# A change to a kernel

A Trainium2 kernel in Tile. Each change is traced through the code before it is run; then its result is given, and at the end why.

## The inputs

From the reference program:

~~~python
kernel_name = 'mk_gnn_preln_d1_gnn_r8_49c34e'
_drawn_inputs = setup_inputs
def setup_inputs(seed: int=0):
    np.random.seed(seed)
    _w = jnp.asarray
    def _rec_inputs():
        import jax
        import jax.numpy as jnp
        _gk = jax.random.key(seed)
        x = -0.000202 + 1 * jax.random.normal(jax.random.fold_in(_gk, 1), (12500, 128), jnp.float32)
        _s = jax.random.randint(jax.random.fold_in(_gk, 2), (200000,), 0, 12500, jnp.int32)
        _d = jax.random.randint(jax.random.fold_in(_gk, 3), (200000,), 0, 12500, jnp.int32)
        _loop = jnp.arange(12500, dtype=jnp.int32)
        src = jnp.concatenate([_s, _d, _loop])
        dst = jnp.concatenate([_d, _s, _loop])
        _o = jnp.argsort(dst, stable=True)
        src = src[_o]
        dst = dst[_o]
        edge_attr_64 = 0.000155561 + 1.00019 * jax.random.normal(jax.random.fold_in(_gk, 11), (412500, 64), jnp.float32)
        return (x, src, dst, edge_attr_64)
    x, src, dst, edge_attr_64 = _rec_inputs()
    def _L0_gnn_setup():
        import jax, jax.numpy as jnp
        import numpy as np
        N_NODES, N_EDGES = (6250, 75000)
        NODE_DIM, EDGE_DIM = (128, 64)
        H, HD = (4, 32)
        key = jax.random.key(seed)
        k = jax.random.split(key, 6)
        node_features = jax.random.normal(k[0], (N_NODES, NODE_DIM), jnp.float32)
        edge_indices = jax.random.randint(k[1], (2, N_EDGES), 0, N_NODES, jnp.int32)
        edge_features = jax.random.normal(k[2], (N_EDGES, EDGE_DIM), jnp.float32)
        W_node = jax.random.normal(k[3], (H * HD, NODE_DIM), jnp.float32) / np.sqrt(NODE_DIM).astype(np.float32)
        W_edge = jax.random.normal(k[4], (H * HD, EDGE_DIM), jnp.float32) / np.sqrt(EDGE_DIM).astype(np.float32)
        a = jax.random.normal(k[5], (H, 3 * HD), jnp.float32)
        return {'node_features': node_features, 'edge_indices': edge_indices, 'edge_features': edge_features, 'W_node': W_node, 'W_edge': W_edge, 'a': a}
    _L0_gnn_all = _L0_gnn_setup()
    _L0_gnn_in = {k: v for k, v in _L0_gnn_all.items() if k in ('W_node', 'W_edge', 'a')}
    del _L0_gnn_all
    return {'x': x, 'src': src, 'dst': dst, 'edge_attr_64': edge_attr_64, 'L0_gnn_W_node': _L0_gnn_in['W_node'], 'L0_gnn_W_edge': _L0_gnn_in['W_edge'], 'L0_gnn_a': _L0_gnn_in['a']}
def setup_inputs(seed=0):
    import zlib
    import numpy as np
    out = dict(_drawn_inputs(seed))
    spreads = {}
    factors = {}
    for name, (base, spread) in spreads.items():
        noise = np.random.default_rng([zlib.crc32(name.encode()), seed]).standard_normal(out[name].shape)
        drawn = base * np.exp(spread * noise) if base else spread * noise
        out[name] = jnp.asarray(drawn.astype(out[name].dtype))
    for name, factor in factors.items():
        out[name] = (out[name] * factor).astype(out[name].dtype)
    return out
~~~

## The kernel

This version passes the check below. Parts that the changes do not touch are left out, as marked.

~~~python
from contextlib import ExitStack
import concourse.bass as bass
import concourse.tile as tile
from concourse import mybir
from concourse.bass import ds
from concourse.masks import make_identity
from concourse._compat import with_exitstack
F32 = mybir.dt.float32
BF16 = mybir.dt.bfloat16
I32 = mybir.dt.int32
U8 = mybir.dt.uint8
AF = mybir.ActivationFunctionType
OP = mybir.AluOpType
AX = mybir.AxisListType
ENG = mybir.EngineType
P = 128
N = 12500
D = 128
E = 412500
K = 64
H = 4
HD = D // H
T = 7
CE = T * P
CT = 2 * T
NCH = -(-E // CE)
LAST = -(-(E - (NCH - 1) * CE) // P)
SB = 4
CB = 2 * SB - 1
NBT = -(-NCH // CB)
ALONE = 4
NSC = -(-(NCH + CB) // 2)
NC2 = NSC * 2
HALF = 4 * P
MB = 2
MC = MB * CB
W = 32
G = 4
RING = 3
AHEAD = 4
EARLY = 5
NB = -(-N // P)
NQ = NB * (P // W)
GB = 7
XB = 9
LOOSE = 2
RAW = (T * CB, 2 * XB)
XS = 3
R = 2 * SB * H
NQT = P // R
AW = HD + 3
HB = HD + 1
EROW = H * AW
ROW = EROW + H
SPLIT = 2 * AW
RUN = (G - 1) * ROW + SPLIT
BUF = max(CE, MC * 2 * AW, CB * H * AW)
BANKS = 2
BIG = 2.0**100
ROWSEMS = 8
WIDE = ROW * 4
NODE = H * 4
LEVELS = 5
RINGS = 8192
RL = 32
SPROWS = 112
FRONT = 64
ACTROWS = 80
EVERY = 2
EPS = 1e-5
def tiles_of(c):
    return 0 if c >= NCH else T if c < NCH - 1 else LAST
def rows_of(c, t):
    return min(P, E - c * CE - t * P)
def chunk_of(b):
    return min(b * CB, NCH)
def by_row(b):
    return (2 if b % EVERY == 0 and b < NBT - 1 else 1) if LOOSE < b < NBT else 0
def merges():
    pairs = [(b, b + MB - 1) for b in range(0, NBT - ALONE, MB)]
    return pairs + [(b, b) for b in range(len(pairs) * MB, NBT)]
def merge_of(b):
    return next((i, j) for i, j in merges() if i <= b <= j)
def chunks_of(first, last):
    return chunk_of(last + 1) - chunk_of(first)
def parts():
    got, b0 = [], 0
    for n in [GB] * (NB // GB - 1) + [GB // 2, GB - GB // 2]:
        last = (b0 + n) * P + 2 * W
        b = next((b for _, b in merges() if chunk_of(b + 1) * CE * N >= last * E), NBT - 1)
        got.append((b0, n, b if b0 + n < NB else NBT - 1))
        b0 += n
    return got
def groups_of(n):
    if n <= 4:
        return [(0, n, 0)]
    return [(0, 4, 0), (n - 4, 4, n - 4)]
# ... lines 98 to 110 left out
):
    nc = tc.nc
    NG = -(-NC2 // P)
    const = ctx.enter_context(tc.tile_pool(name="const", bufs=1))
    dram = ctx.enter_context(tc.tile_pool(name="dram", bufs=1, space=bass.MemoryType.DRAM))
    padded = dram.tile([NB * P + 1, ROW], F32, name="table")
    table = padded[:NB * P, :]
    table_b = padded.bitcast(U8).rearrange("n c -> (n c)")
    near = dram.tile([NB * P, H], F32, name="near")
    near_b = near.bitcast(U8).rearrange("n c -> (n c)")
    pens = dram.tile([NC2, CE + 1], F32, name="pens")
    ident = const.tile([P, P], F32, name="ident")
    make_identity(nc, ident)
    rsame = const.tile([P, W], F32, name="rsame")
    tsel = const.tile([P, P // W], F32, name="tsel")
    riota = const.tile([P, W], F32, name="riota")
    nc.gpsimd.iota(riota, pattern=[[1, W]], base=0, channel_multiplier=0,
                   allow_small_or_imprecise_dtypes=True)
    eps = const.tile([P, 1], F32, name="eps")
    nc.gpsimd.memset(eps, EPS)
    rcol = const.tile([P, 1], F32, name="rcol")
    pid_c = const.tile([P, 1], I32, name="pid_c")
    nc.gpsimd.iota(pid_c, pattern=[[0, 1]], base=0, channel_multiplier=1)
    floor = const.tile([P, NC2], F32, name="floor")
    acc = const.tile([P, NQ, AW], F32, name="acc")
    spared = [0]
    def spare(n):
        spared[0] += n
        return acc.rearrange("p q d -> p (q d)")[:, spared[0] - n:spared[0]]
    lastm = const.tile([P, NC2, 2], F32, name="lastm")
    new = const.tile([P, NC2], F32, name="new")
    shared = const.tile([P, NC2], I32, name="shared")
    q0 = shared[0:1, :]
    row_at = shared[P // 2:P // 2 + NBT - 2, :2 * P]
    least_b = const.tile([1, NC2], I32, name="least_b")
    wa3 = const.tile([P, SB, R], F32, name="wa3")
    ext = const.tile([P, NG, 2], F32, name="ext")
    base = const.tile([1, NC2], F32, name="base")
    bad = const.tile([1, NC2], F32, name="bad")
    left_row = bad[:, :NSC]
    logits = const.tile([P, T, R], F32, name="logits")
    nc.gpsimd.memset(logits, 0.0)
    pen_sb = const.tile([R, CE + 1], F32, name="pen_sb")
    nc.gpsimd.memset(pen_sb, 0.0)
    total = const.tile([1, 1], I32, name="total")
    lw = const.tile([P, CB, W * H], F32, name="lw")
    power = const.tile([P, LEVELS], I32, name="power")
    for k in range(LEVELS):
        nc.vector.memset(power[:, k:k + 1], W >> (k + 1))
    gate = const.tile([P, 1], F32, name="gate")
    carry_m = const.tile([P, 1], F32, name="carry_m")
    nc.gpsimd.memset(carry_m, 0.0)
    carry = const.tile([P, AW - 1], F32, name="carry")
    nc.gpsimd.memset(carry, 0.0)
    near_sems = [tc.alloc_semaphore(f"near{k}") for k in range(2)]
    near_done = [0, 0]
    late_sems, late_done = [tc.alloc_semaphore("late")], [0]
    row_sems = [tc.alloc_semaphore(f"rows{k}") for k in range(ROWSEMS)]
    row_done = [0] * ROWSEMS
    lone_sems = [tc.alloc_semaphore(f"lone{k}") for k in range(ROWSEMS)]
    lone_done = [0] * ROWSEMS
    indices = ctx.enter_context(tc.tile_pool(name="indices", bufs=AHEAD))
    opening = ctx.enter_context(tc.tile_pool(name="ring0", bufs=1))
    second = ctx.enter_context(tc.tile_pool(name="ring1", bufs=1))
    def index(b):
        t = indices.tile([P, CB, 2, T], I32, name="ends")
        nc.sync.dma_start(t.rearrange("p q w t -> p (q w t)"), ends[:, chunk_of(b) * 2 * T:(chunk_of(b) + CB) * 2 * T])
        return t
    with (
        tc.manual_schedule(),
        tc.tile_pool(name="prep3", bufs=2) as p3,
        tc.tile_pool(name="prep1", bufs=1) as p1,
        tc.tile_pool(name="prep2", bufs=2) as p2,
        tc.tile_pool(name="prep_ps1", bufs=1, space=bass.MemoryType.PSUM) as pp1,
        tc.tile_pool(name="prep_ps", bufs=2, space=bass.MemoryType.PSUM) as pps,
    ):
        early = [index(b) for b in range(2)]
        raw = [opening.tile([P, T * CB, ROW], F32, name="hs"), second.tile([P, T * CB, ROW], F32, name="hs")]
# ... lines 189 to 194 left out
        wn = p1.tile([P, D], F32, name="wn")
        nc.scalar.dma_start(wn, w_node)
        we = p1.tile([P, 2, K], F32, name="we")
        for s in range(2):
            nc.scalar.dma_start(we[:, s, :], w_edge)
        ac = p1.tile([P, 3], F32, name="ac")
        nc.scalar.dma_start(ac, a_col)
        first = p1.tile([P, 1], F32, name="first")
        nc.scalar.activation(first, eps, AF.Sqrt)
        pid = p1.tile([P, 1], I32, name="pid")
        nc.vector.tensor_copy(pid, pid_c)
        pr = p1.tile([P, 2], I32, name="pr")
        nc.vector.tensor_scalar(pr[:, 0:1], pid, W - 1, None, op0=OP.bitwise_and)
        nc.vector.tensor_scalar(pr[:, 1:2], pid, 5, None, op0=OP.arith_shift_right)
        prf = p1.tile([P, 2], F32, name="prf")
# ... lines 210 to 217 left out
        tn = p1.tile([P, NB, H], F32, name="tn")
        loaded = []
        def load_extents():
            for g in range(NG):
                n = min(P, NC2 - g * P)
                dch = p3.tile([P, XB, D], F32, name="xg", bufs=5).rearrange("p b d -> p (b d)")[:, :CE].bitcast(I32)
                nc.sync.dma_start(dch[:n, :], dstc[g * P:g * P + n, :])
                loaded.append(dch)
        def lines():
            t = p3.tile([P, XB, D], F32, name="xg", bufs=5).rearrange("p b d -> p (b d)")
            return t[:, :NC2], t[:, NC2:2 * NC2]
        def extent(g):
            n = min(P, NC2 - g * P)
            dch = loaded[g]
            pen = p3.tile([P, XB, ROW], F32, name="rows").rearrange("p b d -> p (b d)")[:, :CE + 1]
            rise = p3.tile([P, XB, D], F32, name="xg", bufs=5).rearrange("p b d -> p (b d)")[:, :CE - 1].bitcast(I32)
            nc.vector.memset(pen[:, ::CE], -BIG)
            nc.vector.tensor_tensor(rise[:n, :], dch[:n, 1:], dch[:n, :CE - 1], op=OP.subtract)
            nc.vector.tensor_scalar(pen[:n, 1:CE], rise[:n, :], 0.0, -BIG, op0=OP.not_equal, op1=OP.mult)
            nc.sync.dma_start(pens[g * P:g * P + n, :], pen[:n, :])
            nc.vector.tensor_reduce(ext[:n, g, 0:1], dch[:n, :], AX.X, OP.min)
            nc.vector.tensor_reduce(ext[:n, g, 1:2], rise[:n, :], AX.X, OP.min)
# ... lines 240 to 243 left out
        def load_rows(b0, n):
# ... lines 245 to 249 left out
            else:
                full = min(n, (N - b0 * P) // P)
                s.x = p3.tile([P, XB, D], F32, name="xg", bufs=5)
# ... lines 253 to 258 left out
            s.stats = p2.tile([P, XB, 2, 3], F32, name="stats", bufs=5)
# ... lines 260 to 265 left out
        def measure(u):
            s = u.s
            for i in range(u.i0, u.i0 + u.m):
                nc.vector.bn_stats(s.stats[:, i, :, :].rearrange("p a b -> p (a b)"), s.x[:, i, :])
            if u is not s.units[-1]:
                return
            n = s.n
            tot = p2.tile([P, XB, 2], F32, name="tot", bufs=5)
            nc.vector.tensor_tensor(tot[:, :n, :], s.stats[:, :n, 0, 1:], s.stats[:, :n, 1, 1:], op=OP.add)
            dif = p2.tile([P, XB], F32, name="dif", bufs=5)
# ... lines 276 to 280 left out
        def root(s):
            n = s.n
            s.rstd = p2.tile([P, XB], F32, name="rstd", bufs=5)
            nc.scalar.activation(s.rstd[:, :n], s.var, AF.Sqrt, bias=eps, scale=1.0 / D)
            rooted.append(s)
        def deviate(s):
            n = s.n
            nc.vector.reciprocal(s.rstd[:, :n], s.rstd[:, :n])
            s.shift = p2.tile([P, XB], F32, name="shift", bufs=5)
            nc.vector.scalar_tensor_tensor(s.shift[:, :n], s.mean2, -0.5, s.rstd[:, :n], op0=OP.mult, op1=OP.mult)
        def normalize(u):
            s = u.s
            u.hn = p2.tile([P, XS, D], F32, name="hn", bufs=3)
            for i in range(u.m):
                k = slice(u.i0 + i, u.i0 + i + 1)
                if i == XS - 1 and u.i0 < 2 * XS:
                    nc.vector.tensor_scalar(u.hn[:, i, :], s.x[:, k, :].rearrange("p b d -> p (b d)"),
                                            s.rstd[:, k], s.shift[:, k], op0=OP.mult, op1=OP.add)
                else:
                    nc.scalar.activation(u.hn[:, i, :], s.x[:, k, :].rearrange("p b d -> p (b d)"), AF.Identity,
                                         scale=s.rstd[:, k], bias=s.shift[:, k])
        def turn(u):
            pt = pps.tile([P, XS, P], F32, name="pt")
            for i in range(u.m):
                nc.tensor.transpose(pt[:, i, :], u.hn[:, i, :], ident)
            u.pt = pt
        def keep_turned(u):
            u.hT = p2.tile([P, XS, P], F32, name="hT", bufs=3)
            nc.vector.tensor_scalar(u.hT[:, :u.m, :], u.pt[:, :u.m, :], 0.0, None, op0=OP.max)
        def project(u):
            u.ph = pps.tile([P, XS, ROW], F32, name="ph")
            for i in range(u.m):
                nc.tensor.matmul(u.ph[:, i, :], u.hT[:, i, :], wall, start=True, stop=True)
        def keep_rows(u):
            s = u.s
            if u is s.units[0] and not s.raw:
                s.rows = p3.tile([P, XB, ROW], F32, name="rows")
            rows = s.rows[:, u.i0:u.i0 + u.m, :]
            nc.scalar.copy(rows, u.ph[:, :u.m, :])
            nc.vector.memset(rows[:, :, :EROW].rearrange("p b (h k) -> p b h k", h=H)[:, :, :, HD:HD + 2], 1.0)
            return s if u is s.units[-1] and not s.raw else None
        def write(s):
            nc.scalar.dma_start(table[s.b0 * P:(s.b0 + s.n) * P, :].rearrange("(b p) c -> p b c", p=P),
                                s.rows[:, :s.n, :])
            nc.vector.tensor_copy(tn[:, s.b0:s.b0 + s.n, :], s.rows[:, :s.n, EROW:])
        def keep_near():
            pn = pp1.tile([NB, H, P], F32, name="pn")
            for h in range(H):
                nc.tensor.transpose(pn[:, h, :], tn[:, :, h], ident)
            turned = p1.tile([NB, P, H], F32, name="turned")
            nc.scalar.copy(turned.rearrange("b p h -> b h p"), pn)
            nc.sync.dma_start(near.rearrange("(b p) h -> b (p h)", p=P), turned.rearrange("b p h -> b (p h)"))
# ... lines 333 to 336 left out
        def load_next():
            if len(groups) < len(sizes):
                s = load_rows(starts[len(groups)], sizes[len(groups)])
                groups.append(s)
                units.extend(s.units)
# ... lines 342 to 352 left out
        a_diag = p1.tile([P, 3, H], F32, name="a_diag")
        nc.vector.tensor_tensor(a_diag, ac[:, :, None].to_broadcast([P, 3, H]),
                                tsel[:, None, :].to_broadcast([P, 3, H]), op=OP.mult)
        pw = pp1.tile([P, D], F32, name="pw")
# ... lines 357 to 359 left out
        pa = pp1.tile([P, 2 * H], F32, name="pw")
# ... lines 361 to 363 left out
        def edge_matrix():
            pe = pp1.tile([P, H], F32, name="pw")
            nc.tensor.matmul(pe, we.rearrange("p s k -> p (s k)"), a_diag[:, 2, :], start=True, stop=True)
            for s in range(2):
                for j in range(SB - s):
                    at = (2 * j + s) * H
                    nc.vector.tensor_copy(wa3[s * K:(s + 1) * K, j, at:at + H], pe[s * K:(s + 1) * K, :])
        def chunk_ranges():
# ... lines 372 to 375 left out
            pb = [pp1.tile([P, NC2], F32, name=f"pb{k}") for k in range(2)]
# ... lines 377 to 422 left out
        while k < len(units):
# ... lines 424 to 435 left out
            if k + 2 < len(units):
                turn(units[k + 2])
                u = units[k + 2]
                if u is u.s.units[-1]:
                    load_next()
            full = keep_rows(units[k]) if 0 <= k else None
            for _ in range(1 if k < whole - 4 else 3):
                if done < min(k + ahead + 1, len(units)) and (done < whole or k >= whole - 4):
                    measure(units[done])
                    done += 1
# ... lines 446 to 459 left out
    work = stack.enter_context(tc.tile_pool(name="work", bufs=1))
    rings = [opening, second, stack.enter_context(tc.tile_pool(name="ring2", bufs=1))]
    ps = stack.enter_context(tc.tile_pool(name="ps", bufs=1, space=bass.MemoryType.PSUM))
    bank = ps.tile([P, T * R + W + GB * 4 + MC * 2 + (LEVELS - 1) * T * CB], F32, name="exr")
# ... lines 464 to 468 left out
    z_ps = ps.tile([2 * R, CE], F32, name="z")
    nc.scalar.copy(rows_ps, riota)
    hot = work.tile([P, T, CB, W], F32, name="hot")
    away = work.tile([P, CB * T], I32, name="away")
    odd = work.tile([P, CB * T], I32, name="odd")
    pick = work.tile([P, T, CB, W * H // 2], F32, name="pick")
    class Batch:
        pass
    def load(s):
        c0 = s.c0
        s.eft = work.tile([P, SB, CE], F32, name="eft")
        full = CB // 2
        nc.sync.dma_start(s.eft[:, :full, :], ef[c0 * K:c0 * K + full * P, :].rearrange("(j p) e -> p j e", p=P))
        nc.sync.dma_start(s.eft[:K, full, :], ef[c0 * K + full * P:(c0 + CB) * K, :])
    def load_near(s):
        _, at = nc.values_load_multi_w_load_instructions(
            least_b[0:1, s.c0:s.c0 + s.chunks], engines=[ENG.SP], min_val=0, max_val=(NB * P - W) * NODE,
            skip_runtime_bounds_check_because="a dst is at most N, and N + W at most NB * P")
        for i, v in enumerate(at):
            by_itself(nc.sync.dma_start(
                lw[:, i, :].bitcast(U8),
                near_b[ds(v, W * NODE)].rearrange("(o c) -> o c", o=1).to_broadcast([P, W * NODE])),
                f"near{s.b}", near_sems, near_done, s.b % 2)
    def spread(s):
        landed(nc.scalar, f"near{s.b}", near_sems, near_done, s.b % 2, lw[:, :, :])
        n = W * H // 2
        nc.scalar.copy(pick[:, :, :s.chunks, :], lw[:, None, :s.chunks, :n].to_broadcast([P, T, s.chunks, n]))
    def choose(s):
# ... lines 497 to 502 left out
        for k in range(LEVELS):
            n = W * H >> (k + 1)
            bit = (bits_ps[:, k, :] if k < LEVELS - 1 else odd).rearrange("p (q t) -> p t q", t=T)[:, :, :s.chunks]
            if k:
                more = pick[:, :, :s.chunks, n:2 * n]
            else:
                more = lw[:, None, :s.chunks, n:].to_broadcast([P, T, s.chunks, n])
            nc.vector.copy_predicated(pick[:, :, :s.chunks, :n], bit[:, :, :, None].to_broadcast([P, T, s.chunks, n]), more)
    def open_rows(s):
        s.hs = raw[s.b] if s.b < 2 else rings[s.b % RING].tile([P, T * CB, ROW], F32, name="hs")
        s.left = P * by_row(s.b)
    def clear_rows(s):
        s.tiles = []
        for t in range(T):
            for q in range(s.chunks):
                if t >= tiles_of(s.c0 + q) or rows_of(s.c0 + q, t) < P:
                    nc.vector.memset(s.hs[:, t * CB + q, :], 0.0)
                if t < tiles_of(s.c0 + q) and t * CB + q >= (RAW[s.b] if s.b < 2 else by_row(s.b)):
                    s.tiles.append((t, q))
    def gather(s, behind=None):
        if behind is not None:
            hold = nc.gpsimd.memset(gate, 0.0)
            tc.add_manual_dep(hold.ins, behind.ins.name,
                              mybir.DependencyInfo(mybir.DependencyClass.Sync, mybir.DependencyReason.DATA))
        for t, q in s.tiles:
            n = rows_of(s.c0 + q, t)
            load = nc.gpsimd.indirect_dma_start(
                out=s.hs[:n, t * CB + q, :], out_offset=None, in_=table[:, :],
                in_offset=bass.IndirectOffsetOnAxis(ap=s.ends[:n, q, 0, t:t + 1], axis=0))
            if s.b == NBT - 1 and t >= EARLY:
                by_itself(load, "late", late_sems, late_done, 0)
            else:
                by_itself(load, f"rows{s.b}", row_sems, row_done, s.b % ROWSEMS)
    def by_itself(load, group, sems, done, k):
        load.then_inc(sems[k], 16)
        done[k] += 16
        tc.add_to_no_dep_group(group, load.ins)
        tc.no_tile_sem_insts.add(load.ins.name)
    def row_by_row(s, engine, kind, n):
        last = s.left
        s.left = max(0, last - n)
        some = last - s.left
        while last > s.left:
            first = max(s.left, last - RL, (last - 1) // P * P)
            _, at = nc.values_load_multi_w_load_instructions(
                row_at[s.b - 2:s.b - 1, first:last], engines=[kind], min_val=0, max_val=(NB * P - 1) * WIDE,
                skip_runtime_bounds_check_because="a src is below N, and N at most NB * P")
            for i, v in enumerate(at, first):
                by_itself(engine.dma_start(s.hs[i % P:i % P + 1, i // P, :].bitcast(U8),
                                           table_b[ds(v, WIDE)].rearrange("(o c) -> o c", o=1)),
                          f"lone{s.b}", lone_sems, lone_done, s.b % ROWSEMS)
            last = first
        return n - some
    def landed(engine, group, sems, done, k, *what):
        wait = engine.wait_ge(sems[k], done[k], synchronizes=[engine.lower_ap(w) for w in what])
        tc.declare_no_dep(wait.ins, group=group, reason="the semaphore counts these loads")
        tc.declare_fence(wait.ins, group=group)
    def load_pen(s):
        s.pen = pen_sb
        rows = pens[s.c0:s.c0 + CB, :]
        nc.sync.dma_start(s.pen[:CB * H, :], rows[:, None, :].to_broadcast([CB, H, CE + 1]))
    def own_half(s, product):
        tc.add_to_no_dep_group(f"z{s.b}", product.ins)
        return product
    def on_half(s, step):
        tc.declare_no_dep(step.ins, group=f"z{s.b + 1}", reason="the next batch has the other 32 partitions")
        tc.add_manual_dep(step.ins, s.made.ins.name, mybir.DependencyInfo(mybir.DependencyClass.Sync, mybir.DependencyReason.DATA))
    def begin(s):
        s.z = z_ps[s.b % 2 * R:(s.b % 2 + 1) * R, :]
        for part in (slice(0, HALF), slice(HALF, CE)):
            for j in range(SB):
                n = P if 2 * j + 1 < CB else K
                s.made = own_half(s, nc.tensor.matmul(s.z[:, part], wa3[:n, j, :], s.eft[:n, j, part],
                                                      start=(j == 0), stop=(j == SB - 1)))
    def mark(s):
        s.hot = hot
        if s.b == NBT - 1:
            s.hot = work.tile([P, SB, CE], F32, name="eft").rearrange("p j e -> p (j e)")[
                :, :T * CB * W].rearrange("p (t q r) -> p t q r", q=CB, r=W)
        dk = work.tile([P, CB * T], I32, name="dk")
        dst = s.ends[:, :, 1, :]
        nc.vector.tensor_scalar(dk.rearrange("p (q t) -> p q t", t=T), dst, W - 1, None, op0=OP.bitwise_and)
        key = work.tile([P, CB * T], F32, name="key")
# ... lines 586 to 593 left out
    def weigh(s, before):
        if s.b:
            landed(nc.vector, f"rows{s.b}", row_sems, row_done, s.b % ROWSEMS,
                   s.hs[:, RAW[1] if s.b == 1 else by_row(s.b):EARLY * CB if s.b == NBT - 1 else T * CB, :],
                   *([s.ends[:, :, :, :]] if s.b < NBT - 1 else []))
        if by_row(s.b):
            landed(nc.vector, f"lone{s.b}", lone_sems, lone_done, s.b % ROWSEMS, s.hs[:, :by_row(s.b), :])
        zst = work.tile([P, T, R], F32, name="zst")
        att = work.tile([P, BUF], F32, name="a")[:R, :CE]
        up = ps.tile([P, BANKS * 512], F32, name="up")[:R, :CE]
        own = s.hs[:, :, :EROW].rearrange("p (t q) (h k) -> p t q h k", t=T, h=H)[:, :, :s.chunks, :, AW - 1]
        def grouped(what, g):
            return what.rearrange("r (t g i) -> r g t i", g=NQT, i=R)[:, g, :, :]
        for t0, t1 in ((0, EARLY), (EARLY, T)) if s.b == NBT - 1 else ((0, T),):
            if t0:
                landed(nc.vector, "late", late_sems, late_done, 0, s.hs[:, EARLY * CB:, :], s.ends[:, :, :, :])
            e0, e1 = t0 * P, t1 * P
            nc.vector.tensor_tensor(logits[:, t0:t1, :s.chunks * H].rearrange("p t (q h) -> p t q h", h=H),
                                    own[:, t0:t1], pick[:, t0:t1, :s.chunks, :H], op=OP.add)
            nc.vector.transpose(zst[:, t0:t1, :].rearrange("p t i -> p (t i)"),
                                logits[:, t0:t1, :].rearrange("p t i -> p (t i)"))
            for g in range(NQT):
                on_half(s, nc.vector.tensor_tensor(grouped(att, g)[:, t0:t1, :], grouped(s.z, g)[:, t0:t1, :],
                                                   zst[g * R:(g + 1) * R, t0:t1, :], op=OP.add))
            z = s.z[:, e0:e1]
            on_half(s, nc.vector.scalar_tensor_tensor(z, att[:, e0:e1], 0.2, att[:, e0:e1], op0=OP.mult, op1=OP.max))
            if before:
                collect(before, 0)
            on_half(s, nc.vector.tensor_tensor_scan(up[:, e0:e1], s.pen[:, e0:e1], z, up[:, e0 - 1:e0] if e0 else 0.0,
                                                    op0=OP.add, op1=OP.max))
        m = work.tile([P, BUF], F32, name="m")[:R, :CE]
        nc.vector.tensor_tensor_scan(m[:, ::-1], s.pen[:, CE:0:-1], up[:, ::-1], 0.0, op0=OP.add, op1=OP.max)
        on_half(s, nc.vector.tensor_tensor(att, s.z, m, op=OP.subtract))
        both = work.tile([P, 2, T, R], F32, name="both")
        for g in range(NQT):
            nc.scalar.activation(both[g * R:(g + 1) * R, 0, :, :], grouped(att, g), AF.Exp)
        if before:
            collect(before, 1)
        for g in range(NQT):
            nc.vector.scalar_tensor_tensor(both[g * R:(g + 1) * R, 1, :, :], grouped(s.pen[:, 1:], g), -1.0 / BIG,
                                           grouped(m, g), op0=OP.mult, op1=OP.mult)
        nc.vector.transpose(ex_ps.rearrange("p t r -> p (t r)"), both[:, 0, :, :].rearrange("p t r -> p (t r)"))
        nc.vector.transpose(zst.rearrange("p t r -> p (t r)"), both[:, 1, :, :].rearrange("p t r -> p (t r)"))
        nc.vector.tensor_copy(own, zst[:, :, :s.chunks * H].rearrange("p t (q h) -> p t q h", h=H))
    def scatter(s):
        by_chunk = s.hs[:, :, :EROW].rearrange("p (t q) k -> p q t k", q=CB)
        flat = s.hs.rearrange("p i c -> p (i c)")
        s.sums = []
        if s.chunks < CB:
            scatter_few(s, by_chunk)
            return
        for g in range(2):
            for q in range(G * g, min(G * (g + 1), s.chunks)):
                rows = by_chunk[:, q, :, :].rearrange("p t (h k) -> p t h k", h=H)[:, :, :, :HB]
                nc.vector.tensor_tensor(
                    rows, rows, ex_ps[:, :, q * H:(q + 1) * H, None].to_broadcast([P, T, H, HB]), op=OP.mult)
            q0 = g * (G - 1)
            pa = ps.tile([P, RUN], F32, name="pa", bufs=3)
            s.sums.append(pa)
            for t in range(T):
                at = (t * CB + q0) * ROW + g * SPLIT
                scattered[s.b] = nc.tensor.matmul(pa, s.hot[:, t, q0:q0 + G, :].rearrange("p q r -> p (q r)"), flat[:, at:at + RUN],
                                 start=(t == 0), stop=(t == T - 1))
    def scatter_few(s, by_chunk):
        for q in range(s.chunks):
# ... lines 659 to 661 left out
            if q % G == 0:
                pa = ps.tile([P, RUN], F32, name="pa", bufs=3)
# ... lines 664 to 670 left out
    def collect(s, g):
        pa = s.sums[g]
        step = G - 1 if s.chunks == CB else G
        first, last = merge_of(s.b)
        if s.b == first and g == 0:
            n = chunks_of(first, last)
            if s.b < NBT - 1:
                r = work.tile([P, AW * (MC + 1)], F32, name="r")
            else:
                r = pick.rearrange("p t q n -> p (t q n)")
            merged[first] = r[:, :AW * (n + 1)].rearrange("p (d c) -> p d c", d=AW)
        for q in range(g * step, min(g * step + G, s.chunks)):
            at = 1 + s.c0 - chunk_of(first) + q
            row = (q - g * step) * W
            for h in range(H):
                k = (q - g * (G - 1)) * ROW + h * AW - g * SPLIT
                if s.chunks < CB:
                    k = h * AW
                if k < 0 or k + AW > RUN:
                    continue
                to = merged[first][h * W:(h + 1) * W, :, at]
                nc.scalar.copy(to, pa[row:row + W, k:k + AW])
    def merge(c0, n, r):
        flat = (AW - 1) * (n + 1)
        f = ps.tile([P, BANKS * 512], F32, name="up")[:, :flat].rearrange("p (d c) -> p d c", d=AW - 1)
        nc.vector.memset(f[:, :, 0], 0.0)
        m = r[:, AW - 1, 1:n + 1]
        run = work.tile([P, MC + 1], F32, name="run")
        nc.vector.tensor_copy(run[:, 0:1], carry_m)
        mc = work.tile([P, MC], F32, name="mc")
# ... lines 701 to 704 left out
        dif = work.tile([P, 2, MC], F32, name="dif")
# ... lines 706 to 709 left out
        scale = work.tile([P, MC], F32, name="scale")
# ... lines 711 to 715 left out
        val = work.tile([P, CE], F32, name="up")[:, :flat].rearrange("p (d c) -> p d c", d=AW - 1)
# ... lines 717 to 720 left out
        put = work.tile([P, BUF], F32, name="a")[:, :MC * 2 * AW].rearrange("p (c j d) -> p c j d", c=MC, j=2)
# ... lines 722 to 736 left out
    def load_chunks(g):
        n = min(P, NC2 - g * P)
        dch = work.tile([P, CE], I32, name="up")
        nc.sync.dma_start(dch[:n, :], dstc[g * P:g * P + n, :])
        return dch[:n, :]
    def highest(g, dch):
        n = min(P, NC2 - g * P)
        nc.vector.memset(ext[:, g, 1:2], 0.0)
        nc.vector.tensor_reduce(ext[:n, g, 1:2], dch, AX.X, OP.max)
    def count_windows():
        far = work.tile([P, NG], I32, name="far")
        nc.vector.tensor_tensor(far, ext[:, :, 1], ext[:, :, 0], op=OP.subtract)
        nc.vector.tensor_scalar(far, far, 5, None, op0=OP.arith_shift_right)
        more = work.tile([P, NG], F32, name="more")
        nc.vector.tensor_copy(more, far)
        row = ps.tile([P, RUN], F32, name="pa", bufs=3)[:1, :NC2]
        for g in range(NG):
            n = min(P, NC2 - g * P)
            nc.tensor.matmul(row[:, g * P:g * P + n], more[:n, g:g + 1], ident[:n, :n], start=True, stop=True)
        return row
    def add_windows(row):
        both = work.tile([1, NC2], F32, name="both")
# ... lines 759 to 761 left out
        sum_f = work.tile([1, 1], F32, name="sum_f")
        nc.vector.tensor_reduce(sum_f, left_row, AX.X, OP.add)
        need = work.tile([P, CE], F32, name="up")[0:1, :NC2]
        nc.vector.memset(need, 0.0)
        for b0, n, b in parts():
            c = chunk_of(b + 1)
            if c < NCH:
                nc.vector.memset(need[:, c:c + 1], float((b0 + n) * (P // W)))
        nc.vector.tensor_tensor(both, q0, need, op=OP.is_lt)
        more_f = work.tile([1, 1], F32, name="more_f")
        nc.vector.tensor_reduce(more_f, both, AX.X, OP.add)
        nc.vector.tensor_scalar(more_f, more_f, 1.0, None, op0=OP.min)
        nc.vector.tensor_tensor(total, more_f, sum_f, op=OP.max)
    held_x = {}
    def load_part(pool, b0, n):
        full = min(n, (N - b0 * P) // P)
        xg = pool.tile([P, GB, D], F32, name="xg")
        nc.sync.dma_start(xg[:, :full, :], x[b0 * P:(b0 + full) * P, :].rearrange("(b p) d -> p b d", p=P))
        if full < n:
            nc.vector.memset(xg[:, full, :], 0.0)
            nc.sync.dma_start(xg[:N - (b0 + full) * P, full, :], x[(b0 + full) * P:N, :])
        return xg
    def finish(pool, psum, tag, em, b0, n, by_act=False):
        q = slice(b0 * 4, (b0 + n) * 4)
        full = min(n, (N - b0 * P) // P)
        left = N - (b0 + full) * P
        xg = held_x.pop(b0, None)
        if xg is None:
            xg = load_part(pool, b0, n)
        em = em[:, :n * 4]
        nc.scalar.activation(em, acc[:, q, AW - 1], AF.Exp, scale=-1.0)
        rest = pool.tile([P, GB * 4], F32, name="rest")[:, :n * 4]
# ... lines 794 to 797 left out
        wgt = pool.tile([P, BUF], F32, name="a")[:, :GB * 4 * HD].rearrange("p (q d) -> p q d", d=HD)
# ... lines 799 to 801 left out
        po = psum.tile([P, 2, 512], F32, name=tag)[:, :, :2 * GB * HD].rearrange("p k (h b d) -> p k h b d", h=2, d=HD)
# ... lines 803 to 813 left out
        def store():
            nc.sync.dma_start(out[b0 * P:(b0 + full) * P, :].rearrange("(b p) d -> p b d", p=P), xg[:, :full, :])
            if full < n:
                nc.scalar.dma_start(out[(b0 + full) * P:N, :], xg[:left, full, :])
# ... lines 818 to 833 left out
    def rows_late(s):
# ... lines 835 to 838 left out
        both = ps.tile([P, BANKS * 512], F32, name="up")
        more = ps.tile([P, RUN], F32, name="pa", bufs=3)
        turned = {}
        for u in range(n // XS + 1):
            if u * XS < n:
                hn = spare(XS * D).rearrange("p (i d) -> p i d", d=D)
                for i in range(XS):
                    k = slice(u * XS + i, u * XS + i + 1)
                    if i == XS - 1:
                        nc.vector.tensor_scalar(hn[:, i, :], s.x[:, k, :].rearrange("p b d -> p (b d)"),
                                                s.rstd[:, k], shift[:, k], op0=OP.mult, op1=OP.add)
                    else:
                        nc.scalar.activation(hn[:, i, :], s.x[:, k, :].rearrange("p b d -> p (b d)"), AF.Identity,
                                             scale=s.rstd[:, k], bias=shift[:, k])
                pt = (more if u % 2 else both)[:, :XS * P]
                for i in range(XS):
                    nc.tensor.transpose(pt[:, i * P:(i + 1) * P], hn[:, i, :], ident)
                turned[u] = spare(XS * P)
                nc.vector.tensor_scalar(turned[u], pt, 0.0, None, op0=OP.max)
            if u:
# ... lines 859 to 863 left out
                nc.vector.memset(rows[:, :, :EROW].rearrange("p b (h k) -> p b h k", h=H)[:, :, :, HD:HD + 2], 1.0)
    batches = {}
    def batch(b):
        if b not in batches:
            s = batches[b] = Batch()
            s.b = b
            s.c0 = chunk_of(b)
            s.chunks = chunk_of(b + 1) - s.c0
        return batches[b]
    stores = []
    def close(s, now):
        first, last = merge_of(s.b)
        if s.b != last:
            return
        merge(chunk_of(first), chunks_of(first, last), merged.pop(first))
        for b0, n, behind in parts():
            if behind == last:
                stores.append(finish(work, ps, "up", em_ps, b0, n, now + 1 < NBT))
    with tc.manual_schedule():
        for k in range(AHEAD):
            batch(k).ends = early[k]
        load_near(batch(0))
        batch(0).hs = raw[0]
        load_pen(batch(0))
        load(batch(0))
        open_rows(batch(1))
        clear_rows(batch(1))
        gather(batch(1))
        begin(batch(0))
        load(batch(1))
        spread(batch(0))
        choose(batch(0))
        begin(batch(1))
        measure_late(batch(1))
        for b in range(NBT - 1):
            s = batch(b)
            batches.pop(b - 2, None)
            before = batches[b - 1] if 1 <= b else None
            if AHEAD <= b + 3 < NBT:
                batch(b + 3).ends = index(b + 3)
            front = 0
            if b:
                front = FRONT - row_by_row(batch(b + 1), nc.sync, ENG.SP, FRONT)
            load_near(batch(b + 1))
            if before and merge_of(b - 1)[1] == b - 1:
                for b0, n, behind in parts():
                    if behind == b - 1 and not held_x:
                        held_x[b0] = load_part(work, b0, n)
            if b:
                gather(batch(b + 1), scattered.get(b - 2))
            if b + 2 < NBT:
                load(batch(b + 2))
            if b + 2 < NBT:
                open_rows(batch(b + 2))
            if b:
                more = max(SPROWS - front, batch(b + 1).left)
                more = row_by_row(batch(b + 1), nc.sync, ENG.SP, more)
                if b + 2 < NBT:
                    row_by_row(batch(b + 2), nc.sync, ENG.SP, min(more, max(0, batch(b + 2).left - ACTROWS)))
            weigh(s, before)
            load_pen(batch(b + 1))
            mark(s)
            for store in stores:
                store()
            stores.clear()
            if b == 4 + NG:
                add_windows(counts)
            scatter(s)
            if b == 0:
                rows_late(batch(1))
            spread(batch(b + 1))
            if before:
                close(before, b)
            dch = load_chunks(b - 2) if 0 <= b - 2 < NG else None
            choose(batch(b + 1))
            if dch is not None:
                highest(b - 2, dch)
            if b == NBT - 2:
                mark(batch(b + 1))
            if b + 2 < NBT:
                begin(batch(b + 2))
            if b == 2 + NG:
                counts = count_windows()
            if b == 1:
                nc.scalar.copy(acc.rearrange("p q d -> p (q d)"), carry_m.to_broadcast([P, NQ * AW]))
            if b + 2 < NBT:
                clear_rows(batch(b + 2))
                row_by_row(batch(b + 2), nc.scalar, ENG.Activation, ACTROWS)
        s, before = batch(NBT - 1), batch(NBT - 2)
        for store in stores:
            store()
        stores.clear()
        for b0, n, behind in parts():
            if behind == s.b:
                held_x[b0] = load_part(work, b0, n)
        for g in range(2):
            collect(before, g)
        weigh(s, None)
        scatter(s)
        close(before, NBT - 2)
        for g in range(2):
            collect(s, g)
        close(s, NBT - 1)
        for store in stores:
            store()
    stack.close()
    stack = ctx.enter_context(ExitStack())
    work = stack.enter_context(tc.tile_pool(name="rest", bufs=1))
    ps = stack.enter_context(tc.tile_pool(name="rest_ps", bufs=1, space=bass.MemoryType.PSUM))
    def window():
        down = work.tile([1, NSC], F32, name="down")
        nc.gpsimd.iota(down, pattern=[[-1, NSC]], base=NSC, channel_multiplier=0,
                       allow_small_or_imprecise_dtypes=True)
        neg_big = work.tile([P, 1], F32, name="neg_big")
        nc.vector.memset(neg_big, -BIG)
        ones = work.tile([1, P], F32, name="ones")
        nc.vector.memset(ones, 1.0)
        rsum = work.tile([P, P // W, W], F32, name="rsum")
        nc.vector.tensor_copy(rsum, rsame[:, None, :].to_broadcast([P, P // W, W]))
        tn = work.tile([P, NB, H], F32, name="tn")
        nc.sync.dma_start(tn, table[:, EROW:].rearrange("(b p) h -> p b h", p=P))
        tq = work.tile([P, NQ], F32, name="tq")
        for s in range(P // W):
            ptn = ps.tile([P, NB], F32, name="pz")
# ... lines 988 to 992 left out
        hit = work.tile([1, NSC], F32, name="hit")
        nc.vector.scalar_tensor_tensor(hit, left_row, 0.0, down, op0=OP.is_gt, op1=OP.mult)
        first = work.tile([1, 1], F32, name="first")
        nc.vector.tensor_reduce(first, hit, AX.X, OP.max)
        sel = work.tile([1, NSC], F32, name="sel")
        nc.vector.tensor_scalar(sel, down, first, None, op0=OP.is_equal)
        got = work.tile([1, 3], F32, name="got")
# ... lines 1000 to 1004 left out
        start = work.tile([1, 2], F32, name="start")
        nc.vector.scalar_tensor_tensor(start, got[:, 0:1].to_broadcast([1, 2]), float(W), got[:, 1:3],
                                       op0=OP.mult, op1=OP.add)
        none = work.tile([1, 1], F32, name="none")
        nc.vector.tensor_scalar(none, first, 0.0, 1e6, op0=OP.is_equal, op1=OP.mult)
        nc.vector.tensor_scalar(start, start, none, None, op0=OP.add)
        vals = work.tile([1, 3], I32, name="vals")
        nc.vector.tensor_scalar(first, first, -1.0, float(NSC), op0=OP.mult, op1=OP.add)
        nc.vector.tensor_scalar(vals[:, 0:1], first, float(NSC - 1), None, op0=OP.min)
        low = work.tile([1, 2], F32, name="low")
# ... lines 1015 to 1020 left out
        eft = work.tile([P, CE], F32, name="eft")
        nc.sync.dma_start(eft, ef.rearrange("(s p) e -> s p e", p=P)[ds(sc, 1), :, :].rearrange("o p e -> p (o e)"))
        by_step = ends.rearrange("p (s c w t) -> p s c w t", c=2, w=2, t=T)
        src_w = work.tile([P, CT], I32, name="src_w")
        dw = work.tile([P, CT], I32, name="dst_w")
# ... lines 1026 to 1028 left out
        hs = work.tile([P, CT, ROW], F32, name="hs")
# ... lines 1030 to 1034 left out
        pst = ps.tile([P, 2], F32, name="pz")
        nc.tensor.matmul(pst, ones, start, start=True, stop=True)
        stc = work.tile([P, 2], F32, name="stc")
        nc.vector.tensor_copy(stc, pst)
        rel = work.tile([P, 2, T], F32, name="rel")
        nc.vector.tensor_tensor(rel, dw.rearrange("p (c t) -> p c t", c=2),
                                stc[:, :, None].to_broadcast([P, 2, T]), op=OP.subtract)
        far = work.tile([P, 2, T], F32, name="far")
# ... lines 1043 to 1046 left out
        key_w = work.tile([P, CT], F32, name="key_w")
        nc.vector.tensor_tensor(key_w, far.rearrange("p c t -> p (c t)"), dw, op=OP.add)
        sti = work.tile([P, 2], I32, name="sti")
        nc.vector.tensor_copy(sti, stc)
        nc.vector.tensor_scalar(sti, sti, W - 1, None, op0=OP.bitwise_and)
        rem = work.tile([P, 2], F32, name="rem")
        nc.vector.tensor_copy(rem, sti)
        mask = work.tile([P, 2, 2], F32, name="mask")
        nc.vector.tensor_scalar(mask[:, :, 0], rem, rcol, None, op0=OP.is_le)
        nc.vector.tensor_scalar(mask[:, :, 1], rem, rcol, None, op0=OP.is_gt)
        hmask = work.tile([P, 2, H, 2], F32, name="hmask")
        nc.vector.tensor_tensor(hmask, mask[:, :, None, :].to_broadcast([P, 2, H, 2]),
                                tsel[:, None, :, None].to_broadcast([P, 2, H, 2]), op=OP.mult)
        hot = work.tile([P, CT, W], F32, name="hot")
        nc.vector.tensor_tensor(hot, riota[:, None, :].to_broadcast([P, CT, W]),
                                key_w[:, :, None].to_broadcast([P, CT, W]), op=OP.is_equal)
        pen = work.tile([P, CT, W], F32, name="pen")
        nc.scalar.activation(pen, hot, AF.Identity, scale=BIG, bias=neg_big)
        pz = ps.tile([P, CE], F32, name="pz2")
        for part in (slice(0, HALF), slice(HALF, CE)):
            nc.tensor.matmul(pz[:W, part], wa3[:, 0, :], eft[:, part], start=True, stop=True)
        ze = work.tile([W, CE], F32, name="ze")
        nc.vector.tensor_copy(ze, pz[:W, :])
        pzt = ps.tile([P, T, W], F32, name="pz")
        for t in range(T):
            nc.tensor.transpose(pzt[:, t, :], ze[:, t * P:(t + 1) * P], ident[:W, :W])
        z = work.tile([P, CT, H], F32, name="z")
# ... lines 1074 to 1078 left out
        pt = ps.tile([P, 4, P], F32, name="pt")
# ... lines 1080 to 1082 left out
        hot_t = work.tile([P, 4, P], F32, name="hot_t")
        nc.scalar.copy(hot_t, pt)
        fade = work.tile([P, 2, 2], F32, name="fade")
        d = work.tile([P, 2, 2, H, 2], F32, name="d")
        for c in range(2):
            g = work.tile([P, T, H, W], F32, name="g")
# ... lines 1089 to 1091 left out
            pg = ps.tile([P, T * P], F32, name="pg")
            for i in range(T):
                nc.tensor.transpose(pg[:, i * P:(i + 1) * P], g[:, i, :, :].rearrange("p h r -> p (h r)"), ident)
            zmax = work.tile([P, 1], F32, name="zmax")
# ... lines 1096 to 1098 left out
            u = work.tile([P, 2], F32, name="u")
            nc.vector.scalar_tensor_tensor(u, tt, zmax, mask[:, c, :], op0=OP.add, op1=OP.mult)
            tm = work.tile([P, 2, 2], F32, name="tm")
# ... lines 1102 to 1108 left out
        dr = work.tile([P, 2, 2 * H], F32, name="dr")
        nc.vector.tensor_reduce(dr, d.rearrange("p c k h j -> p c (k h) j"), AX.X, OP.add)
        pe = ps.tile([P, CT + 2, 2 * H], F32, name="pe")
# ... lines 1112 to 1114 left out
        bd = work.tile([P, 2, 4, 2 * H], F32, name="bd")
        nc.vector.tensor_tensor(bd, ptm[:, :, None, :].to_broadcast([P, 2, 4, 2 * H]),
                                tsel[:, None, :, None].to_broadcast([P, 2, 4, 2 * H]), op=OP.mult)
        for i, (c, f, w, u) in enumerate(groups):
            end = groups[i + 1][1] if i + 1 < len(groups) and groups[i + 1][0] == c else T
            nc.tensor.matmul(pe[:, c * T + f:c * T + end, :].rearrange("p t k -> p (t k)"),
                             hot_t[:w * W, i, :], bd[:w * W, c, :end - f, :].rearrange("p t k -> p (t k)"),
                             start=True, stop=True)
        att = work.tile([P, CT, H], F32, name="att")
# ... lines 1124 to 1129 left out
        pa = ps.tile([P, 2, H * AW], F32, name="pa")
        pas = work.tile([P, 2, H * AW], F32, name="pas")
        t2 = ps.tile([P, 2, AW], F32, name="pt")
# ... lines 1133 to 1145 left out
        for c in range(2):
            cols = acc[:, ds(q[c], 2), :AW - 1]
            t3 = work.tile([P, 2, AW - 1], F32, name="t3")
# ... lines 1149 to 1153 left out
        rest = work.tile([1, 1], F32, name="left")
        nc.vector.tensor_reduce(rest, left_row, AX.X, OP.max)
        done = work.tile([1, 1], I32, name="done")
        nc.vector.tensor_scalar(done, rest, 0.0, None, op0=OP.is_le)
        rounds = nc.values_load(done[0:1, 0:1], min_val=0, max_val=1)
        with tc.For_i(0, rounds, 1):
            for b0 in range(0, NB, GB):
                finish(work, ps, "pg", ps.tile([P, GB * 4], F32, name="pz"), b0, min(GB, NB - b0))()
# ... lines 1162 to 1164 left out
def kernel(x, src, dst, edge_attr_64, L0_gnn_W_node, L0_gnn_W_edge, L0_gnn_a):
# ... lines 1166 to 1168 left out
    def padded(v, fill):
        full = np.full((NC2 * CE,) + v.shape[1:], fill, v.dtype)
        full[:E] = v
        return full
# ... lines 1173 to 1175 left out
    arrays = {
# ... lines 1177 to 1179 left out
        "lone": np.ascontiguousarray(
            s[2 * CB:NBT * CB].reshape(NBT - 2, CB, T, P)[:, :2, 0, :]).reshape(NBT - 2, 2 * P),
        "dstc": d.reshape(NC2, CE),
        "ef": np.ascontiguousarray(f).reshape(NC2 * K, CE),
# ... lines 1184 to 1189 left out
    args = [nc.dram_tensor(f"in_{k}", v.shape, mybir.dt.from_np(v.dtype), kind="ExternalInput").ap()
            for k, v in arrays.items()]
    args.append(nc.dram_tensor("out_0", (N, D), F32, kind="ExternalOutput").ap())
# ... lines 1193 to 1197 left out
~~~

## The check

Each version is built for the chip and then run in the instruction-level simulator with its race detector on. The run must end, and the outputs must be finite and agree with the reference within bounds. A version can fail by a data race, a semaphore race, a deadlock, NaN or inf, wrong values, a read of memory that it has not written, or a refusal by the build. The simulator fills memory that was never written with NaN and refuses most reads of bytes that still belong to an earlier tile. Tile gives a tile its slot at its first write; tiles of one tag take their slots in the order in which the code first writes them, while other ready work may be reordered; a deadlock over slots is found when the kernel is built.

## Change 1, to the kernel above

~~~diff
--- before.py
+++ after.py
@@ -898,7 +898,8 @@
         for b in range(NBT - 1):
             s = batch(b)
             batches.pop(b - 2, None)
-            before = batches[b - 1] if 1 <= b else None
+            before = batches[b - 1] if 1 <= b <= NBT - ALONE else None
+            soon = b >= NBT - ALONE
             if AHEAD <= b + 3 < NBT:
                 batch(b + 3).ends = index(b + 3)
             front = 0
@@ -946,21 +947,25 @@
                 counts = count_windows()
             if b == 1:
                 nc.scalar.copy(acc.rearrange("p q d -> p (q d)"), carry_m.to_broadcast([P, NQ * AW]))
+            if soon:
+                for b0, n, behind in parts():
+                    if behind == b and not held_x:
+                        held_x[b0] = load_part(work, b0, n)
+                for g in range(2):
+                    collect(s, g)
+                close(s, b)
             if b + 2 < NBT:
                 clear_rows(batch(b + 2))
                 row_by_row(batch(b + 2), nc.scalar, ENG.Activation, ACTROWS)
-        s, before = batch(NBT - 1), batch(NBT - 2)
+        s = batch(NBT - 1)
         for store in stores:
             store()
         stores.clear()
         for b0, n, behind in parts():
             if behind == s.b:
                 held_x[b0] = load_part(work, b0, n)
-        for g in range(2):
-            collect(before, g)
         weigh(s, None)
         scatter(s)
-        close(before, NBT - 2)
         for g in range(2):
             collect(s, g)
         close(s, NBT - 1)
~~~

### Trace

1. Hunks in order.
 - Hunk 1: `before = batches[b - 1] if 1 <= b <= NBT - ALONE else None` and `soon = b >= NBT - ALONE`. This steers `weigh(s, before)`, the early `load_part` (tag `xg`) and `close(before, b)`.
 - Hunk 2: at the end of an iteration with `soon`, `load_part` into `xg`, two `collect(s, g)` (ScalarE copies from the `pa` PSUM slots into tag `r`), and `close(s, b)` (`merge`, perhaps `finish`: tags `run`, `mc`, `dif`, `scale`, `a`, `up` in both pools, `em_ps`, `acc`, `carry`).
 - Hunk 3: the tail loses the two `collect(before, g)` and `close(before, NBT - 2)`.

2. Constants. NCH = ceil(412500/896) = 461, CB = 7, NBT = 66, so the loop runs b = 0..64 and NBT - ALONE = 62. `merges()` gives (0,1)...(60,61), then (62,62), (63,63), (64,64), (65,65). `before` therefore exists for b = 1..62, and `soon` holds for 62, 63 and 64.

3. Is each batch collected and merged exactly once, in order?
 - b = 1: `before` is batch 0, as in the old code; `soon` is false.
 - b = 31: `before` is 30, a first of its pair, so `close` returns at `if s.b != last`.
 - b = 62: `weigh` collects 61, `close(before, b)` merges 60-61, then the new block collects 62 and merges it.
 - b = 63 and 64: `before` is None, and the new block handles the batch itself.
 - Tail: 65.

 The `carry` order is 60-61, 62, 63, 64, 65. No batch is dropped or doubled. `batches.pop(b - 2, None)` at b = 63 removes 61, already closed.

4. Do `s.sums` and `merged[first]` exist for the moved calls? `scatter(s)` fills `s.sums` earlier in the same iteration. `collect(s, 0)` sees `s.b == first and g == 0`, takes a new `r` and registers it. For 62..64 chunks is 7, so step is 3 and `at` runs 1..7; both halves are written before `merge`. The bodies of `merge` are partly left out, but its arguments (c0 = 434, 441, 448; n = 7) are those of the old code.

5. Tag `r` has one slot. At b = 62 the tile of pair 60-61 is last read by `merge` inside `close(before, b)`, which is written before the new `collect(s, 0)`. ScalarE then waits for VectorE work already queued; nothing in that merge waits for the later copies. At 63 and 64 the previous `r` was read in the preceding iteration. Batch 65 uses `pick`, last read by the addition in `weigh(s, None)`, before `collect(s, 0)` in the tail. The slot order closes.

6. Can the new `load_part` deadlock on tag `xg`, whose pool has one buffer? `finish` returns a store that is issued only in the next iteration, on the same sync queue; a load written before that store would block it for ever. So the parts need numbers.
 - Sizes are thirteen 7s, then 3 and 4, over NB = 98 blocks.
 - b0 = 84, n = 7: last = 91·128 + 64 = 11712, needing 431.4 chunks, so 7(b+1) ≥ 431.4; merge end 61.
 - b0 = 91, n = 3: last = 12096, needing 445.5 chunks; 7·64 = 448, so merge end 63.
 - b0 = 94, n = 4: reaches 98, so 65.

 No part is behind 62 or 64.

7. Walk `xg` by hand.
 - b = 62: the top block loads part 84 since `before` is 61; `close(before, b)` pops it and appends its store; the new block finds no part behind 62.
 - b = 63: `store()` runs after `mark(s)`, so the sync queue has that store first. At the end the new block finds part 91 with `held_x` empty and loads it: the slot waits only for an earlier store. `close(s, 63)` pops it and appends a store.
 - b = 64: that store is issued after `mark(s)`; no part is behind 64.
 - Tail: `stores` is empty, and part 94 is loaded after the store of 91.

 On every trip the load follows the previous store, which removes the cycle.

8. PSUM tag `pa`, three slots, two per `scatter`. At 62 the two tiles of 61 are read by the collects in `weigh`, before `scatter(s)`. At 63 the tiles of 62 were read at the end of iteration 62, before `scatter` of 63 is written. Slots are freed earlier than before. The tail's `scatter_few` with 6 chunks takes a tile at q = 0 and 4: two, with all of 64's already released.

9. PSUM tag `up`, one slot. The order at 62 is the scan tile of `weigh`, `f` of merge 60-61, `po` of part 84, then `f` of merge 62. Might the deferred store still read `po`, so that `f` waits on an instruction written later? The printed `store` holds only DMAs from `xg`, and DMA cannot reach PSUM, as the Trainium skill's page "PSUM — Partial Sum Buffer" states; the rest of `finish` is issued at the call. So `po` has no reader after the call. The work tags `a` and `up` follow the same sequence on the same queues.

10. Does a removed collect take a needed wait from `weigh`? Those were ScalarE copies of `pa`, between VectorE steps of `weigh`. The `z` steps are ordered by `on_half`, which names `s.made`, and `both` is tracked between `AF.Exp` and the transpose. b = 0 and the tail call `weigh` with None too; the gathers' waits are inside `landed`, which stays.

11. Engine neighbours of the added code. At b = 62 and 63 it stands in the code after `begin(batch(b + 2))`, whose `eft` load was issued early in the iteration. On ScalarE it follows `spread(batch(b + 1))` and precedes `row_by_row(batch(b + 2), nc.scalar, ...)`; the collects wait for `scatter(s)`, already queued on PE. At b = 63 those ACT row loads of batch 65 are merely later, and `weigh` of 65 counts them by `lone_done`, which is summed at trace time. `scatter(s)` for 62..64 depends on rows issued before the new block: no cycle. At 64 `mark(batch(b + 1))` puts its one-hots in a fresh `eft` tile, so `hot`, read by `scatter` of 64, is untouched.

12. PSUM bank and write hazards. `em_ps`, `ex_ps` and the bit rows share the `exr` tile; new accesses to it carry no no-dep group, so Tile orders same-bank pairs. `collect` reads a `pa` tile after its last matmul, a tracked dependency. No semaphore is added, and no wait on one moves.

13. Value check for part 91. It is finished after merge 63, its `behind` batch, with `now + 1 < NBT` giving 64 < 66; the old call gave 65 < 66, the same flag. `acc` holds the same merges at that point.

14. Weighing: no fault was found. The riskiest access is the `load_part` at the end of b = 63 into the single `xg` slot; it is closed by `store()` after `mark(s)` in that iteration, together with no part being behind 62. The unseen bodies of `merge` and `finish` leave a small remainder. The forecast is that the check is met.

Verdict before the run: it passes the check (chance of passing: 88 in 100).

### Result

The version passed the check. It also gave the right result on a Trainium2 chip.

## Why change 1 passed

A near version deadlocked:

~~~text
DeadlockException: Deadlock detected!
Tile xg_58234 (needed by I-58235, InstDMACopy from kernel.py::779) is waiting for a slot of tag 'xg' (without tag= or offset=, a tile's tag is its name) of pool 'work' (bufs=1); all of that tag's slots are held by xg_57003.
If the tiles on a line above must be live at the same time, raise bufs= for their tag or give some of them another tag.
  line 1194, in kernel: with tile.TileContext(nc) as tc:
~~~

From that version to this one:

~~~diff
--- before.py
+++ after.py
@@ -907,7 +907,8 @@
                 front = FRONT - row_by_row(batch(b + 1), nc.sync, ENG.SP, FRONT)
             load_near(batch(b + 1))
-            for b0, n, behind in parts():
-                if (before and behind == b - 1 or soon and behind == b) and not held_x:
-                    held_x[b0] = load_part(work, b0, n)
+            if before and merge_of(b - 1)[1] == b - 1:
+                for b0, n, behind in parts():
+                    if behind == b - 1 and not held_x:
+                        held_x[b0] = load_part(work, b0, n)
             if b:
                 gather(batch(b + 1), scattered.get(b - 2))
@@ -948,4 +949,7 @@
                 nc.scalar.copy(acc.rearrange("p q d -> p (q d)"), carry_m.to_broadcast([P, NQ * AW]))
             if soon:
+                for b0, n, behind in parts():
+                    if behind == b and not held_x:
+                        held_x[b0] = load_part(work, b0, n)
                 for g in range(2):
                     collect(s, g)
~~~

The most fragile access is the load of part 91 into tag `xg`, which has one slot. At b = 62, `close(before, b)` runs `finish` on part 84 and only appends its store. That store is issued at b = 63, by the loop `for store in stores:` after `mark(s)`, and it is the last access to the slot. The load of part 91 (its `behind` is 63) must therefore be written after that loop. Change 1 keeps this so: under `if soon:`, the test `if behind == b and not held_x:` stands at the end of the iteration.

The near version had one block at the top, with `soon and behind == b`. At b = 63 it wrote the load of part 91 before the store loop. The load needs the slot, the slot waits for the store, and the store comes later on the same `nc.sync` queue. The message names the tag, `bufs=1`, waiting `xg_58234` and holder `xg_57003`; that these are parts 91 and 84 is likely, not stated. The rule, that a one-slot tile's last access must be issued before the next tile's first write when both are on the same queue, comes from the code and the message.

The trace in hindsight. Steps 6 and 7 decided it: `behind` recounts to 61, 63 and 65 for parts 84, 91 and 94, and the store of 84 precedes the load of 91 at b = 63. They name the cycle that the near version hit. Step 12 rests on left-out lines when it puts `em_ps`, `ex_ps` and the bit rows in the `exr` tile; only the tile's size is printed. Steps 4, 8 and 9 lean on partly hidden `merge`, `scatter_few` and `finish`. The result settles those doubts for this run, and the chip run gave the right values too.

To carry over. Under `tc.manual_schedule()`, when a load into a one-slot tag is moved and the previous tile's store is deferred, find the iteration and the line that issue that store, and check that the load is written after it on that queue.
